# A change to a kernel

A Trainium2 kernel in raw Bass. Each change is traced through the code before it is run; then its result is given, and at the end why.

## The inputs

The reference program's inputs, by name, type and shape:

~~~text
x: float32 [128, 64, 1024]
itok_B_0_7: int32 [128]
itok_B_2182_4065: int32 [128]
itok_B_78_3631: int32 [128]
_lenS: int32 [128]
L0_cond_W_sess: float32 [8, 64, 128]
L0_cond_b_sess: float32 [8, 128]
L0_cond_W2: float32 [128, 64]
L0_cond_b2: float32 [64]
L1_cond_log_dt: float32 [64]
L1_cond_C: float32 [64, 64, 2]
L1_cond_log_A_real: float32 [64, 64]
L1_cond_A_imag: float32 [64, 64]
L1_cond_D: float32 [64]
~~~

## The kernel

This version passes the check below. Parts that the changes do not touch are left out, as marked.

~~~python
import math
from contextlib import ExitStack
import concourse.bass as bass
from concourse import mybir
ALU = mybir.AluOpType
ACT = mybir.ActivationFunctionType
AX_X = mybir.AxisListType.X
F32 = mybir.dt.float32
F16 = mybir.dt.float16
I32 = mybir.dt.int32
P = 128
SCALE = 256.0
UNSCALE = 1.0 / (SCALE * SCALE)
MAGIC = 12582912.0
TWO_PI_PARTS = (6.28125, 0.0019353071795864769)
LN2_PARTS = (0.693359375, -2.12194440054691e-04)
PI_BELOW = 3.1415925
LOWEST = -87.0
TWICE_SIN_HALF = (1.0176144365843791e-08, -3.095157979216937e-06, 0.0005208156304236139, -0.04166664486098041,
                  0.999999995696675)
COS_HALF = (-2.543995175047166e-10, 9.671914653951473e-08, -2.1700562699592253e-05, 0.0026041647592272,
            -0.12499999838779512, 0.9999999997790227)
# ... lines 23 to 39 left out
):
    B, H, T = x.shape
    S, _, HID = W_sess.shape
    N = A_imag.shape[1]
    assert B == P and HID == P and 2 * H == P and 2 * N == P
    HALF = T // 2
    PAIRS = B // 2
    NB = T // P
    CHUNK = 256
    CHUNKS = T // CHUNK
    PER = CHUNK // P
    TA = TB = 16
    BASES = (1, 4, 16, 64, 256)
    assert TA * TB == CHUNK and HALF == 512 and CHUNKS == 4 and PER == 2
    KROW = CHUNK + P
    S_SCALE = 16.0
    C_SCALE = SCALE * SCALE / S_SCALE
    x1_dram = nc.dram_tensor("x1_scratch", (H, B, T), F32).ap()
    k_dram = nc.dram_tensor("k_bounce", (H, CHUNK), F32).ap()
    k_scratch = nc.dram_tensor("k_halves", (2, H, KROW), F16)
    halves_dram = k_scratch.ap()
    NX = 8
    NW = 12
    XS = 12
    XO = XS - NX
    NS = 4
    NT = 4
    KG = 4
    HG = H // KG
    AHEAD = 3
    with ExitStack() as ctx:
        def sb(name, shape, dt):
            return ctx.enter_context(nc.sbuf_tensor(name, shape, dt))
        def sem(name):
            return ctx.enter_context(nc.semaphore(name))
        psum = ctx.enter_context(nc.psum_tensor("psum", [P, 8, HALF], F32))
# ... lines 76 to 110 left out
        tab_k = sb("tab_k", [P, 5, H], F32)
        pow_c = sb("pow_c", [P, 4, 4, H], F32)
        pow_s = sb("pow_s", [P, 4, 4, H], F32)
        pow_t = sb("pow_t", [P, 4, H], F32)
        near_c = sb("near_c", [P, H, TB + 1], F32)
        near_s = sb("near_s", [P, H, TB + 1], F32)
        far_c = sb("far_c", [P, H, TA], F32)
        far_s = sb("far_s", [P, H, TA], F32)
        outer = sb("outer", [P, H, TA], F32)
        far_u = sb("far_u", [P, H, 2, TA], F32)
        far_v = sb("far_v", [P, H, 2, TA], F32)
# ... lines 122 to 132 left out
        d_col = sb("d_col", [H, 1], F32)
        xt = sb("xt", [P, XS, T], F32)
        xs = sb("xs", [P, NS, 2, T], F16)
        hid = sb("hid", [P, 2, 2, T], F32)
# ... lines 137 to 166 left out
        s_wsplit = sem("s_wsplit")
        s_par2 = sem("s_par2")
        s_parT = sem("s_parT")
        s_abs2 = sem("s_abs2")
        s_re = sem("s_re")
        s_inv = sem("s_inv")
        s_pool = sem("s_pool")
        s_parC = sem("s_parC")
        s_trig = sem("s_trig")
        s_gmat = sem("s_gmat")
        s_kmm = sem("s_kmm")
        s_kraw = sem("s_kraw")
        s_kbounce = sem("s_kbounce")
        s_krow = sem("s_krow")
        s_ksplit = sem("s_ksplit")
        s_kstored = sem("s_kstored")
        x_loaded = [sem(f"x_loaded{n}") for n in range(XS)]
        w_loaded = [sem(f"w_loaded{n}") for n in range(NW)]
        x1_stored = [sem(f"x1_stored{n}") for n in range(XS)]
        hi_by_act = sem("hi_by_act")
        hi_by_dve = sem("hi_by_dve")
        x_split = sem("x_split")
        h_ready = sem("h_ready")
        gelu_done = sem("gelu_done")
        o_ready = sem("o_ready")
        x1_ready = sem("x1_ready")
        t_loaded = [sem(f"t_loaded{n}") for n in range(NT)]
        c_loaded = [sem(f"c_loaded{n}") for n in range(NX)]
        out_stored = [sem(f"out_stored{n}") for n in range(NX)]
        c_last = sem("c_last")
        turned = sem("turned")
        u_hi_done = sem("u_hi_done")
        u_split = sem("u_split")
        conv_done = sem("conv_done")
        y_scaled = sem("y_scaled")
        out_ready = sem("out_ready")
        mask_ready = sem("mask_ready")
        gen_parts = sem("gen_parts")
        gen_made = sem("gen_made")
        gen_turned = sem("gen_turned")
        in_hi_done = sem("in_hi_done")
        in_split = sem("in_split")
        out_hi_done = sem("out_hi_done")
        out_split = sem("out_split")
        turn_made = sem("turn_made")
        state_made = sem("state_made")
        state_hi_done = sem("state_hi_done")
        state_split = sem("state_split")
        act_passed = sem("act_passed")
        pool_passed = sem("pool_passed")
        dve_passed = sem("dve_passed")
        tmp_done = sem("tmp_done")
        def hid_banks(s, j):
            at = 2 * (s % 2) if j == 0 else 4
            return psum[:, at:at + 2, :]
        mlp_banks = psum[:, 6:8, :]
        def flat(banks):
            return banks.rearrange("p a n -> p (a n)")
        def turn_bank(q):
            return psum[:, q, :]
        def y_bank(h, half):
            return psum[:, 2 + 2 * (h % 2) + half, :]
        def state_bank(c):
            at = 0 if c < 2 else B
            return psum[:, 6 if c == 0 else 7, at:at + B]
        in_bank = psum[:, 6, 0:CHUNK]
        mask = iota_t[:]
        small_col = {}
        def sm(name):
            if name not in small_col:
                small_col[name] = len(small_col)
            return small[:, small_col[name], :]
        kpsum = psum[:, 6, 0:HG * TB].rearrange("p (h b) -> p h b", b=TB)
        TRIG_PAIR = 8
        K_PAIR = 48
        SPLIT_PAIR = 56
        TOEP_PAIR = 59
        SHARE_PAIR = 40
        CSTEPS = H // NX
        EARLY = 2
        def parts_of(h):
            return 5 if h == 0 else 6 if h < EARLY else 2 if h < PARTED else 1
        PARTED = 5
        def by_dve(p):
            return p >= SHARE_PAIR and p % 2 == 1
        def act_halves(p):
            return p + 1 if p < SHARE_PAIR else SHARE_PAIR + (p - SHARE_PAIR) // 2 + 1
        def dve_halves(p):
            return (p - SHARE_PAIR) // 2 + 1
        def stored(p):
            return x1_stored[p % XS], 32 * (p // XS + 1)
        def load_rows(queue, h, begin, end):
            queue.dma_start(xt[begin:end, XO + h, :], x1_dram[h, begin:end, :]).then_inc(c_loaded[h], 16)
        block = ctx.enter_context(nc.Block())
        @block.sync
        def _(sp):
            for n, src in enumerate((channel_counts, session_ids, seq_lens)):
                sp.dma_start(ids_i[:, n, :], src.rearrange("(a b) -> a b", a=1)).then_inc(s_ids, 16)
            def load_x(p):
                sp.dma_start(xt[:, p % XS, :], x[2 * p:2 * p + 2].rearrange("b c t -> (b c) t")).then_inc(x_loaded[p % XS], 16)
            def store_x1(p):
                for j in range(2):
                    sp.dma_start(x1_dram[:, 2 * p + j:2 * p + j + 1, :].rearrange("c b t -> (c b) t"),
                                 xt[j * H:(j + 1) * H, p % XS, :]).then_inc(x1_stored[p % XS], 16)
            w_flat = w_tab[:].rearrange("p s h d -> p (s h d)")
            def offsets(at, n):
                _, values = nc.values_load_multi_w_load_instructions(
                    w_offset[0:1, 1, at:at + n], engines=[mybir.EngineType.SP],
                    min_val=0, max_val=(S - 1) * 2 * HID,
                    skip_runtime_bounds_check_because="w_offset is clamped to the table where it is made")
                return values
            def load_w(p, at):
                sp.dma_start(w_second[H:P, p % NW, :, :].rearrange("p h d -> p (h d)"),
                             w_flat[:, bass.ds(at, 2 * HID)]).then_inc(w_loaded[p % NW], 16)
            def stage1():
                for p in range(PAIRS):
                    if p % NX == 1 and p + NW - 1 < PAIRS:
                        at = offsets(p + NW - 1, min(NX, PAIRS - (p + NW - 1)))
                    if p == TRIG_PAIR:
                        store_zeros()
                    if p == K_PAIR + 2:
                        store_turned()
                    if p == K_PAIR + 4:
                        load_turned()
                    sp.wait_ge(x1_ready, 2 * p + 2)
                    if PAIRS - 4 <= p < PAIRS - 2:
                        for h in range(EARLY):
                            copy_rows(h, p)
                    store_x1(p)
                    q = p + XS - 2
                    if p >= 2 and q < PAIRS:
                        sp.wait_ge(*stored(q - XS))
                        load_x(q)
                    if p >= 1 and p + NW - 1 < PAIRS:
                        load_w(p + NW - 1, at[(p - 1) % NX])
                    if p == SPLIT_PAIR + 1:
                        store_kernel()
                    if TOEP_PAIR <= p < TOEP_PAIR + 2:
                        if p == TOEP_PAIR:
                            sp.wait_ge(s_kstored, 64)
                        load_toeplitz(p - TOEP_PAIR, p - TOEP_PAIR)
                    if p == PAIRS - 3:
                        for n in range(PAIRS - NX, PAIRS - 4):
                            sp.wait_ge(*stored(n))
                        for h in range(EARLY):
                            load_rows(sp, h, 2 * (PAIRS - NX), 2 * (PAIRS - 4))
                    if p == PAIRS - 1:
                        for h in range(EARLY + 1, PARTED):
                            load_rows(sp, h, 0, 2 * (PAIRS - NX))
            def store_turned():
                sp.wait_ge(s_kraw, 1)
                for g in range(KG):
                    sp.dma_start(k_dram[g * HG:(g + 1) * HG].rearrange("h (a b) -> a h b", b=TB),
                                 k_raw[g * 32:g * 32 + TA]).then_inc(s_kbounce, 16)
            def load_turned():
                sp.wait_ge(s_kbounce, 16 * KG)
                sp.dma_start(k_rows[:], k_dram).then_inc(s_krow, 16)
            def store_kernel():
                sp.wait_ge(s_ksplit, 1)
                for half, src in enumerate((k_hi, k_lo)):
                    sp.dma_start(halves_dram[half, :, 0:CHUNK], src[:]).then_inc(s_kstored, 16)
            def store_zeros():
                sp.wait_ge(s_zeros, 1)
                for half in range(2):
                    sp.dma_start(halves_dram[half, :, CHUNK:KROW], zeros16[:]).then_inc(s_kstored, 16)
            def load_toeplitz(h, slot):
                row = halves_dram[:, bass.ds(h, 1), :]
                sp.dma_start(toep[:, slot % NT, :, :], bass.AP(k_scratch, row.offset, [[1, P], [H * KROW, 2], [1, CHUNK]])
                             ).then_inc(t_loaded[slot % NT], 16)
            def copy_rows(h, p):
                sp.dma_start(xt[2 * p:2 * p + 2, XO + h, :], xt[h:H + h + 1:H, p % XS, :]).then_inc(c_loaded[h], 16)
            load_x(0)
            for ap, src in ((par[:, 0:N], log_A_real), (par[:, N:2 * N], A_imag),
                            (par[:, 2 * N:4 * N], C.rearrange("h n z -> h (n z)")), (ex[:, 0, :], log_dt.partition_broadcast(P))):
                sp.dma_start(ap, src).then_inc(s_par, 16)
            load_x(1)
            sp.wait_ge(s_offset, 1)
            at = offsets(0, NX)
            load_x(2)
            sp.dma_start(w2_sb[:], W2).then_inc(s_small, 16)
            sp.wait_ge(s_wsplit, 1)
            load_w(0, at[0])
            for j in range(2):
                sp.dma_start(b2_col[j * H:(j + 1) * H, :], b2.rearrange("(s a) -> s a", a=1)).then_inc(s_small, 16)
            load_w(1, at[1])
            sp.dma_start(d_col[:], D.rearrange("(s a) -> s a", a=1)).then_inc(s_small, 16)
            load_w(2, at[2])
            for p in range(3, NX):
                load_x(p)
                load_w(p, at[p])
            sp.dma_start(len_i[:], conv_lens.rearrange("(b a) -> b a", a=1)).then_inc(s_lens, 16)
            at = offsets(NX, NW - NX)
            for p in range(NX, NW):
                load_x(p)
                load_w(p, at[p - NX])
            stage1()
            def load_channel(h, slot):
                sp.dma_start(xt[:, XO + slot, :], x1_dram[bass.ds(h, 1)].rearrange("a b t -> (a b) t")).then_inc(c_loaded[slot], 16)
            def store_out(h, slot):
                sp.dma_start(out[:, bass.ds(h, 1), :].rearrange("b a t -> (b a) t"), xt[:, XO + slot, :]).then_inc(out_stored[slot], 16)
            def stage2_step(i, first, last):
                for s in range(NX):
                    h = i * NX + s
                    if last and s == NX - 1:
                        for half in range(2):
                            sp.wait_ge(out_ready, 2 * h + 1 + half)
                            cols = slice(half * HALF, (half + 1) * HALF)
                            sp.dma_start(out[:, h, cols], xt[:, XO + s, cols]).then_inc(out_stored[s], 16)
                    else:
                        sp.wait_ge(out_ready, 2 * h + 2)
                        store_out(h, s)
                    if not (last and s > 0) and not (first and s == 0):
                        nxt = (s + NX - 1) % NX
                        sp.wait_ge(out_stored[nxt], 16 * (i + (1 if s > 0 else 0)))
                        load_channel(h + NX - 1, nxt)
                    if not (last and s + NT >= NX):
                        load_toeplitz(h + NT, s)
            for p in range(PAIRS - 4, PAIRS):
                sp.wait_ge(*stored(p))
            for h in range(EARLY, PARTED):
                load_rows(sp, h, 2 * (PAIRS - NX), 2 * PAIRS)
            for h in range(PARTED, NX):
                load_channel(h, h)
                if h - PARTED < NT - 2:
                    load_toeplitz(h - PARTED + 2, h - PARTED + 2)
            stage2_step(0, True, False)
            with sp.Fori(1, CSTEPS - 1) as i:
                stage2_step(i, False, False)
            stage2_step(CSTEPS - 1, False, True)
            for s in range(NX):
                sp.wait_ge(out_stored[s], 16 * (CSTEPS + (1 if s == NX - 1 else 0)))
        @block.gpsimd
        def _(pool):
            nc.gpsimd.iota(iota_t[:], pattern=[[1, T]], base=0, channel_multiplier=0,
                           allow_small_or_imprecise_dtypes=True).then_inc(s_iota, 1)
            for n, base in enumerate(BASES):
                nc.gpsimd.memset(times[:, n:n + 1], float(base)).then_inc(s_iota, 1)
            nc.gpsimd.iota(part_index[:], pattern=[[0, 1]], base=0, channel_multiplier=1,
                           allow_small_or_imprecise_dtypes=True).then_inc(s_iota, 1)
            nc.gpsimd.memset(ident[:], 0.0).then_inc(s_ident0, 1)
            pool.wait_ge(s_ident0, 1)
            nc.gpsimd.affine_select(out=ident[:], in_=ident[:], compare_op=ALU.not_equal, fill=1.0, base=0,
                                    pattern=[[-1, P]], channel_multiplier=1).then_inc(s_ident, 1)
            done = [0]
            def link(ins):
                done[0] += 1
                ins.then_inc(s_pool, 1)
                pool.wait_ge(s_pool, done[0])
            mul = lambda o, a, b: nc.gpsimd.tensor_tensor(o, a, b, ALU.mult)
            add = lambda o, a, b: nc.gpsimd.tensor_tensor(o, a, b, ALU.add)
            sub = lambda o, a, b: nc.gpsimd.tensor_tensor(o, a, b, ALU.subtract)
            line = lambda o, a, m, c: nc.gpsimd.tensor_scalar(o, a, m, c, ALU.mult, ALU.add)
            shifted = lambda o, a, c, m: nc.gpsimd.tensor_scalar(o, a, c, m, ALU.add, ALU.mult)
            scaled = lambda o, a, m: nc.gpsimd.tensor_scalar(o, a, m, 1.0, ALU.mult, ALU.mult)
            pool.wait_ge(s_parC, 1)
            pool.wait_ge(s_par, 64)
            link(scaled(ex[:, 1, :], parT[:, 0, :], 1.0))
            v = ex[:]
            k = expo[:, 0:2, :]
            acc = expo[:, 2:4, :]
            link(line(k, v, 1.0 / math.log(2.0), MAGIC))
            link(shifted(k, k, -MAGIC, 1.0))
            for part in LN2_PARTS:
                link(scaled(acc, k, -part))
                link(add(v, v, acc))
            link(line(acc, v, 1.0 / math.factorial(7), 1.0 / math.factorial(6)))
            for n in range(5, -1, -1):
                link(mul(acc, acc, v))
                link(shifted(acc, acc, 1.0 / math.factorial(n), 1.0))
            link(shifted(v.bitcast(I32), k, 127.0, float(1 << 23)))
            link(mul(ex[:], acc, v))
            dt, rate = ex[:, 0, :], ex[:, 1, :]
            a_im, c_re, c_im = parT[:, 1, :], parT[:, 2, :], parT[:, 3, :]
            mul(sm("im"), a_im, dt)
            scaled(sm("a_re"), rate, -1.0)
            mul(sm("aim2"), a_im, a_im)
            link(mul(sm("abs2"), rate, rate))
            add(sm("abs2"), sm("abs2"), sm("aim2")).then_inc(s_abs2, 1)
            mul(sm("re"), sm("a_re"), dt).then_inc(s_re, 1)
            pool.wait_ge(s_re, 1)
            def over_times(v):
                return (v.unsqueeze(1).to_broadcast([P, 5, H]), times[:].unsqueeze(2).to_broadcast([P, 5, H]))
            mul(tab_re[:], *over_times(sm("re")))
            link(mul(tab_im[:], *over_times(sm("im"))))
            link(line(tab_k[:], tab_im[:], 1.0 / (2.0 * math.pi), MAGIC))
            link(nc.gpsimd.tensor_scalar(tab_k[:], tab_k[:], -MAGIC, -TWO_PI_PARTS[0], ALU.add, ALU.mult))
            link(add(tab_im[:], tab_im[:], tab_k[:]))
            link(scaled(tab_k[:], tab_k[:], TWO_PI_PARTS[1] / TWO_PI_PARTS[0]))
            link(add(tab_im[:], tab_im[:], tab_k[:]))
            link(nc.gpsimd.tensor_scalar(tab_im[:], tab_im[:], PI_BELOW, -PI_BELOW, ALU.min, ALU.max))
            def polynomial(o, a, factors):
                link(line(o, a, factors[0], factors[1]))
                for c in factors[2:]:
                    link(mul(o, o, a))
                    link(shifted(o, o, c, 1.0))
            turns = outer[:].rearrange("p h x -> p (h x)")[:, 0:5 * H].rearrange("p (k h) -> p k h", h=H)
            link(mul(tab_k[:], tab_im[:], tab_im[:]))
            polynomial(tab_c[:], tab_k[:], TWICE_SIN_HALF)
            link(mul(tab_c[:], tab_c[:], tab_im[:]))
            polynomial(turns, tab_k[:], COS_HALF)
            link(mul(tab_im[:], tab_c[:], turns))
            link(nc.gpsimd.tensor_scalar(tab_re[:], tab_re[:], LOWEST, 0.0, ALU.max, ALU.min))
            link(line(tab_k[:], tab_re[:], 1.0 / math.log(2.0), MAGIC))
            link(shifted(tab_k[:], tab_k[:], -MAGIC, 1.0))
            for part in LN2_PARTS:
                link(scaled(turns, tab_k[:], -part))
                link(add(tab_re[:], tab_re[:], turns))
            polynomial(turns, tab_re[:], [1.0 / math.factorial(n) for n in range(7, -1, -1)])
            link(shifted(tab_re[:].bitcast(I32), tab_k[:], 127.0, float(1 << 23)))
            link(mul(tab_re[:], turns, tab_re[:]))
            scaled(ident2[:], ident[:, 0:N], 1.0)
            nc.gpsimd.memset(pow_c[:, :, 3, :], 1.0)
            link(nc.gpsimd.memset(pow_s[:, :, 3, :], 0.0))
            link(add(ident2[:], ident2[:], ident[:, N:P]))
            scaled(sm("sin"), tab_im[:, 0, :], 1.0)
            link(mul(tab_c[:], tab_c[:], tab_c[:]))
            link(scaled(sm("sin2"), tab_c[:, 0, :], 0.25))
            mul(tab_im[:], tab_im[:], tab_re[:])
            link(line(tab_c[:], tab_c[:], -0.5, 1.0))
            link(mul(tab_c[:], tab_c[:], tab_re[:]))
            one_c, one_s = tab_c[:, 0:4, :], tab_im[:, 0:4, :]
            scaled(pow_c[:, :, 2, :], one_c, 1.0)
            link(scaled(pow_s[:, :, 2, :], one_s, 1.0))
            for k in (1, 0):
                less_c, less_s = pow_c[:, :, k + 1, :], pow_s[:, :, k + 1, :]
                mul(pow_c[:, :, k, :], less_c, one_c)
                mul(pow_t[:], less_s, one_s)
                link(mul(pow_s[:, :, k, :], less_s, one_c))
                link(sub(pow_c[:, :, k, :], pow_c[:, :, k, :], pow_t[:]))
                link(mul(pow_t[:], less_c, one_s))
                link(add(pow_s[:, :, k, :], pow_s[:, :, k, :], pow_t[:]))
            def spread(dst_c, dst_s, base):
                shape = [P, H // 4, 4, 4]
                quarters = [slice(q * (H // 4), (q + 1) * (H // 4)) for q in range(4)]
                by_low = lambda t, hs: t[:, base, :, hs].rearrange("p k h -> p h k").unsqueeze(2).to_broadcast(shape)
                by_high = lambda t, hs: t[:, base + 1, :, hs].rearrange("p k h -> p h k").unsqueeze(3).to_broadcast(shape)
                split = lambda t, hs: t[:, hs].rearrange("p h (x y) -> p h x y", y=4)
                for a, b, dst, join in ((pow_c, pow_s, dst_c, sub), (pow_s, pow_c, dst_s, add)):
                    for hs in quarters:
                        mul(split(dst, hs), by_low(a, hs), by_high(pow_c, hs))
                        ins = mul(split(outer, hs), by_low(b, hs), by_high(pow_s, hs))
                    link(ins)
                    for hs in quarters:
                        ins = join(dst[:, hs], dst[:, hs], outer[:, hs])
                    link(ins)
            def in_quarters(op, *operands):
                for q in range(4):
                    ins = op(*(v[:, q * (H // 4):(q + 1) * (H // 4)] for v in operands))
                return ins
            def by_halves(dst, top, bottom, sign):
                link(in_quarters(lambda o, a: scaled(o, a, 1.0), dst[0:N], top[0:N]))
                link(in_quarters(lambda o, a: scaled(o, a, sign), dst[N:P], bottom[N:P]))
            spread(near_c[:, :, 1:], near_s[:, :, 1:], 0)
            scaled(near_c[:, :, 0], tab_c[:, 2, :], 1.0)
            link(scaled(near_s[:, :, 0], tab_im[:, 2, :], 1.0))
            by_halves(emat[:], near_c[:, :, 1:], near_s[:, :, 1:], 1.0)
            spread(far_c[:], far_s[:], 2)
            pool.wait_ge(s_inv, 1)
            link(mul(sm("em1"), sm("inv_t"), sm("t_step")))
            line(sm("cos"), sm("sin2"), -2.0, 1.0)
            link(line(sm("exp"), sm("em1"), 2.0, 1.0))
            mul(sm("er"), sm("em1"), sm("cos"))
            link(mul(sm("ei"), sm("exp"), sm("sin")))
            sub(sm("er"), sm("er"), sm("sin2"))
            link(scaled(sm("ei"), sm("ei"), 0.5))
            scaled(sm("inv"), sm("inv"), 4.0)
            mul(sm("zr"), sm("er"), sm("a_re"))
            mul(sm("zr2"), sm("ei"), a_im)
            mul(sm("zi"), sm("ei"), sm("a_re"))
            link(mul(sm("zi2"), sm("er"), a_im))
            add(sm("zr"), sm("zr"), sm("zr2"))
            link(sub(sm("zi"), sm("zi"), sm("zi2")))
            mul(sm("zr"), sm("zr"), sm("inv"))
            link(mul(sm("zi"), sm("zi"), sm("inv")))
            mul(sm("er"), c_re, sm("zr"))
            mul(sm("zr2"), c_im, sm("zi"))
            mul(sm("ei"), c_re, sm("zi"))
            link(mul(sm("zi2"), c_im, sm("zr")))
            sub(sm("er"), sm("er"), sm("zr2"))
            link(add(sm("ei"), sm("ei"), sm("zi2")))
            negated = lambda o, a, m: nc.gpsimd.tensor_scalar(o, a, m, -1.0, ALU.mult, ALU.mult)
            scaled(sm("p_top"), sm("er"), is_top[:, 0:1])
            negated(sm("q_top"), sm("ei"), is_top[:, 0:1])
            negated(sm("gp"), sm("ei"), is_bottom[:, 0:1])
            link(negated(sm("gq"), sm("er"), is_bottom[:, 0:1]))
            add(sm("gp"), sm("gp"), sm("p_top"))
            link(add(sm("gq"), sm("gq"), sm("q_top")))
            per_mode = lambda t: sm(t).unsqueeze(2).to_broadcast([P, H, TA])
            for dst, first, second, join in ((far_u[:, :, 0, :], "gp", "gq", add), (far_v[:, :, 0, :], "gq", "gp", sub)):
                in_quarters(mul, dst, far_c[:], per_mode(first))
                link(in_quarters(mul, outer[:], far_s[:], per_mode(second)))
                ins = in_quarters(join, dst, dst, outer[:])
                if join is add:
                    ins.then_inc(s_gmat, 1)
                    pool.wait_ge(s_gmat, 1)
                else:
                    link(ins)
            by_halves(far_u[:, :, 1, :], far_c[:], far_s[:], 1.0)
            link(in_quarters(lambda o, a: scaled(o, a, -1.0), far_v[0:N, :, 1, :], far_s[0:N]))
            link(in_quarters(lambda o, a: scaled(o, a, 1.0), far_v[N:P, :, 1, :], far_c[N:P]))
            whole_c, whole_s = tab_c[:, 4, :], tab_im[:, 4, :]
            scaled(turn_c[:, 0, :], whole_c, is_top[:, 0:1])
            scaled(turn_t[:, 0, :], whole_s, is_bottom[:, 0:1])
            scaled(turn_c[:, 1, :], whole_s, is_top[:, 0:1])
            link(scaled(turn_t[:, 1, :], whole_c, is_bottom[:, 0:1]))
            sub(turn_c[:, 0, :], turn_c[:, 0, :], turn_t[:, 0, :])
            link(add(turn_c[:, 1, :], turn_c[:, 1, :], turn_t[:, 1, :]))
            link(scaled(turn_c[:], turn_c[:], C_SCALE))
            link(scaled(turn_hl[:, :, 0, :].rearrange("p h k -> p k h"), turn_c[:], 1.0))
            link(scaled(turn_t[:], turn_hl[:, :, 0, :].rearrange("p h k -> p k h"), 1.0))
            link(sub(turn_hl[:, :, 1, :].rearrange("p h k -> p k h"), turn_c[:], turn_t[:]))
            pool.wait_ge(s_small, 64)
            pool.wait_ge(s_krow, 16)
            last = k_rows[:, CHUNK - 1:CHUNK]
            link(line(d_col[:], d_col[:], 1.0, 1.0))
            link(add(last, last, d_col[:]))
            link(scaled(k_rows[:], k_rows[:], SCALE))
            link(scaled(k_hi[:], k_rows[:], 1.0))
            sub(k_lo[:], k_rows[:], k_hi[:]).then_inc(s_ksplit, 1)
            def make_tables(i, s, first):
                h = i * NX + s
                at = s % 2
                shape = [P, 2, TA, TB]
                def near(t):
                    row = t[:, bass.ds(h, 1), 0:TB]
                    return bass.AP(row.tensor, row.offset, [row.ap[0], [1, 2], [0, TA], [1, TB]])
                far = lambda t: t[:, bass.ds(h, 1), :, :].rearrange("p a w x -> p (a w) x").unsqueeze(3).to_broadcast(shape)
                square = lambda t: t.rearrange("p w (x y) -> p w x y", y=TB)
                if not (first and s < 2):
                    pool.wait_ge(gen_turned, h - 1)
                    pool.wait_ge(out_split, h - 1)
                if not (first and s == 0):
                    pool.wait_ge(gen_made, h)
                parts = [slice(w, w + 1) for w in range(2)] if first and s < 2 else [slice(0, 2)]
                for w in parts:
                    mul(square(gen[:, at])[:, w], far(far_u)[:, w], near(near_c)[:, w])
                    ins = mul(square(gen_t[:])[:, w], far(far_v)[:, w], near(near_s)[:, w])
                ins.then_inc(gen_parts, 1)
                pool.wait_ge(gen_parts, h + 1)
# ... lines 606 to 611 left out
                mul(turn_tab[:, at].rearrange("p f (k n) -> p (f k) n", n=N),
                    turn_hl[:, bass.ds(h, 1)].rearrange("p a f k -> p (a f k)").unsqueeze(2).to_broadcast([P, 4, N]),
                    ident2[:].unsqueeze(1).to_broadcast([P, 4, N])).then_inc(turn_made, 1)
                pool.wait_ge(gen_made, h + 1)
                pool.sem_inc(pool_passed, 1)
                scaled(out_tab[:, at, 0, :], gen[:, at, 0, :], C_SCALE).then_inc(out_hi_done, 1)
            for s in range(NX):
                make_tables(0, s, True)
# ... lines 620 to 623 left out
        def _(act):
            act.dma_start(ws_raw[:], W_sess.rearrange("s c d -> c s d")).then_inc(s_wraw, 16)
            act.dma_start(bs_sb[:], b_sess).then_inc(s_bs, 16)
            def split_hi(p):
                act.wait_ge(x_loaded[p % XS], 16 * (p // XS + 1))
                if p >= NS:
                    act.wait_ge(h_ready, p - NS + 1)
                act.sem_inc(act_passed, 1)
                nc.scalar.activation(xs[:, p % NS, 0, :], xt[:, p % XS, :], ACT.Copy,
                                     scale=channel_scale[:, p:p + 1]).then_inc(hi_by_act, 1)
            def evacuate_kernel():
                act.wait_ge(s_kmm, 1)
                nc.scalar.activation(k_raw[:], kpsum, ACT.Copy).then_inc(s_kraw, 1)
            def stage1(begin, end):
                for p in range(begin, end):
# ... lines 639 to 641 left out
                    for j in (1, 0):
                        act.sem_inc(act_passed, 1)
                        nc.scalar.activation(hid[:, p % 2, j, :], flat(hid_banks(p, j)), ACT.Gelu,
                                             bias=bias_all[:, 2 * p + j:2 * p + j + 1],
                                             scale=UNSCALE).then_inc(gelu_done, 1)
                        if p == K_PAIR and j == 1:
                            evacuate_kernel()
                    if p + AHEAD < PAIRS and not by_dve(p + AHEAD):
                        split_hi(p + AHEAD)
                    if p == PAIRS - 4:
                        for n in range(PAIRS - XS, PAIRS - NX):
                            act.wait_ge(*stored(n))
                    if PAIRS - 4 <= p < PAIRS - 4 + EARLY + 1:
                        load_rows(act, p - (PAIRS - 4), 0, 2 * (PAIRS - NX))
            def copy_last_rows():
                for p in (PAIRS - 2, PAIRS - 1):
                    act.wait_ge(x1_ready, 2 * p + 2)
                    for h in range(EARLY):
                        done = c_last if h == 0 and p == PAIRS - 1 else c_loaded[h]
                        act.dma_start(xt[2 * p:2 * p + 2, XO + h, :], xt[h:H + h + 1:H, p % XS, :]).then_inc(done, 16)
            act.wait_ge(s_zeros, 1)
            nc.scalar.activation(warm[:], zeros16[:, 0:1], ACT.Gelu)
# ... lines 664 to 674 left out
            def split_u(i, s, q):
                h = i * NX + s
                act.wait_ge(turned, 2 * h + q + 1)
                act.sem_inc(act_passed, 1)
                nc.scalar.activation(u_hi[:, s % 2, q * (NB // 2):(q + 1) * (NB // 2), :].rearrange("p k b -> p (k b)"),
                                     turn_bank(q), ACT.Copy, scale=SCALE).then_inc(u_hi_done, 1)
            def split_in(i, s):
                h = i * NX + s
                act.wait_ge(gen_turned, h + 1)
                nc.scalar.activation(in_tab[:, s % 2, 0].rearrange("p k m -> p (k m)"), in_bank, ACT.Copy,
                                     scale=SCALE).then_inc(in_hi_done, 1)
            def split_state(h, c):
                act.wait_ge(state_made, 3 * h + c + 1)
                nc.scalar.activation(state[:, c, 0, :], state_bank(c), ACT.Copy,
                                     scale=S_SCALE * UNSCALE).then_inc(state_hi_done, 1)
            def unscale(h, s, half):
                act.wait_ge(conv_done, 2 * h + 2 - half)
                nc.scalar.activation(y_bank(s, half), y_bank(s, half), ACT.Copy, scale=UNSCALE).then_inc(y_scaled, 1)
# ... lines 693 to 721 left out
        def _(dve):
            chain = [0]
            def link(ins):
                chain[0] += 1
                ins.then_inc(s_chain, 1)
                dve.wait_ge(s_chain, chain[0])
            V = nc.vector
# ... lines 729 to 743 left out
            cnt_all, sid_all, seq_all = (psum[:, 3, n * B:(n + 1) * B] for n in range(3))
            of_pair = lambda t, j: t[j * H:(j + 1) * H, :].rearrange("p (n j) -> p n j", j=2)[:, :, j]
            for j in range(2):
                q = slice(j * H, (j + 1) * H)
                ins = V.tensor_scalar(channel_scale[q, :], of_pair(cnt_all, j), chan_of_part[q, 0:1], SCALE,
                                      ALU.is_gt, ALU.mult)
# ... lines 750 to 753 left out
            def spread_parameters():
                dve.wait_ge(s_par, 64)
                c_parts = par[:, 2 * N:4 * N].rearrange("h (n z) -> h n z", z=2)
                for k, v in enumerate((par[:, 0:N], par[:, N:2 * N], c_parts[:, :, 0], c_parts[:, :, 1])):
                    ins = V.tensor_copy(par2[:, k], v.unsqueeze(1).to_broadcast([H, 2, N]))
                ins.then_inc(s_par2, 1)
            def take_parameters():
                dve.wait_ge(s_parT, 1)
                V.tensor_copy(parT[:], psum[:, 6, 0:4 * H].rearrange("p (k h) -> p k h", k=4)).then_inc(s_parC, 1)
            def find_shortest():
                link(V.tensor_reduce(seq_min[:, 0:1], ids_f[:, 2, :], AX_X, ALU.min))
                link(V.tensor_copy(seq_min_i[:], seq_min[:, 0:1]))
            def reciprocals():
                dve.wait_ge(s_abs2, 1)
                dve.wait_ge(s_trig, 1)
                link(V.tensor_scalar(sm("one_minus_t"), sm("t_step"), -1.0, 1.0, ALU.mult, ALU.add))
                V.reciprocal(sm("inv"), sm("abs2"))
                V.reciprocal(sm("inv_t"), sm("one_minus_t")).then_inc(s_inv, 1)
            def split_hi(p):
                dve.wait_ge(h_ready, p - NS + 1)
                dve.wait_ge(x_loaded[p % XS], 16 * (p // XS + 1))
                dve.sem_inc(dve_passed, 1)
                V.tensor_scalar(xs[:, p % NS, 0, :], xt[:, p % XS, :], channel_scale[:, p:p + 1], None,
                                ALU.mult).then_inc(hi_by_dve, 1)
            def split_lo(p):
                if by_dve(p):
                    dve.wait_ge(hi_by_dve, dve_halves(p))
                else:
                    dve.wait_ge(hi_by_act, act_halves(p))
                V.scalar_tensor_tensor(out=xs[:, p % NS, 1, :], in0=xt[:, p % XS, :],
                                       scalar=channel_scale[:, p:p + 1], in1=xs[:, p % NS, 0, :],
                                       op0=ALU.mult, op1=ALU.subtract).then_inc(x_split, 1)
            def add_mlp(p, masked):
                s = p % XS
                if not masked:
                    for half in range(2):
                        cols = slice(half * HALF, (half + 1) * HALF)
                        dve.wait_ge(o_ready, 2 * p + half + 1)
                        V.scalar_tensor_tensor(out=xt[:, s, cols], in0=mlp_banks[:, half, :], scalar=b2_col[:, 0:1],
                                               in1=xt[:, s, cols], op0=ALU.add, op1=ALU.add).then_inc(x1_ready, 1)
                    return
                dve.wait_ge(o_ready, 2 * p + 2)
                if p > 0:
# ... lines 797 to 804 left out
            def stage1(masked):
                for p in range(PAIRS):
                    if p == TRIG_PAIR:
                        reciprocals()
                    if p + AHEAD < PAIRS:
                        if by_dve(p + AHEAD):
                            split_hi(p + AHEAD)
                        split_lo(p + AHEAD)
                    add_mlp(p, masked)
            def split_u(i, s, q):
                h = i * NX + s
                blocks = slice(q * (NB // 2), (q + 1) * (NB // 2))
                dve.wait_ge(u_hi_done, 2 * h + q + 1)
                V.scalar_tensor_tensor(out=u_lo[:, s % 2, blocks, :].rearrange("p k b -> p (k b)"),
                                       in0=turn_bank(q), scalar=SCALE,
                                       in1=u_hi[:, s % 2, blocks, :].rearrange("p k b -> p (k b)"),
                                       op0=ALU.mult, op1=ALU.subtract).then_inc(u_split, 1)
            def split_in(i, s):
                h = i * NX + s
                dve.wait_ge(in_hi_done, h + 1)
                V.scalar_tensor_tensor(out=in_tab[:, s % 2, 1].rearrange("p k m -> p (k m)"), in0=in_bank, scalar=SCALE,
                                       in1=in_tab[:, s % 2, 0].rearrange("p k m -> p (k m)"),
                                       op0=ALU.mult, op1=ALU.subtract).then_inc(in_split, 1)
            def split_out(i, s):
                h = i * NX + s
                dve.wait_ge(out_hi_done, h + 1)
                dve.sem_inc(dve_passed, 1)
                V.scalar_tensor_tensor(out=out_tab[:, s % 2, 1, :], in0=gen[:, s % 2, 0, :], scalar=C_SCALE,
                                       in1=out_tab[:, s % 2, 0, :], op0=ALU.mult, op1=ALU.subtract).then_inc(out_split, 1)
            def split_state(h, c):
                dve.wait_ge(state_hi_done, 3 * h + c + 1)
                V.scalar_tensor_tensor(out=state[:, c, 1, :], in0=state_bank(c), scalar=S_SCALE * UNSCALE,
                                       in1=state[:, c, 0, :], op0=ALU.mult, op1=ALU.subtract).then_inc(state_split, 1)
            def finish(h, s, half):
                dve.wait_ge(y_scaled, 2 * h + 2 - half)
                dve.sem_inc(dve_passed, 1)
                y = y_bank(s, half)
                backwards = bass.AP(y.tensor, y.offset + HALF - 1, [y.ap[0], [-1, HALF]])
                cols = slice((1 - half) * HALF, (2 - half) * HALF)
                V.copy_predicated(xt[:, XO + s % NX, cols], mask[:, cols].bitcast(I32), backwards).then_inc(out_ready, 1)
            def step2(i, first, last):
# ... lines 846 to 904 left out
        def _(pe):
            M = nc.tensor.matmul
            def keep_busy(n):
                for _ in range(n):
                    M(psum[:, 0, 0:P], zeros16[:], zeros16[:], start=True, stop=True)
# ... lines 910 to 918 left out
            def turn_parameters():
                pe.wait_ge(s_par2, 1)
                pe.wait_ge(s_ident, 1)
                for k in range(4):
                    ins = nc.tensor.transpose(psum[:, 6, k * H:(k + 1) * H], par2[:, k].rearrange("h a n -> h (a n)"),
                                              ident[0:H, 0:H])
                ins.then_inc(s_parT, 1)
            w_flat = w_tab[:].rearrange("p s h d -> p (s h d)")
            def offsets(i):
                _, values = nc.values_load_multi_w_load_instructions(
                    w_offset[0:1, 0, bass.ds(i * NX, NX)], engines=[mybir.EngineType.PE],
                    min_val=0, max_val=(S - 1) * 2 * HID,
                    skip_runtime_bounds_check_because="w_offset is clamped to the table where it is made")
                return values
            def hidden(p, at):
                pe.wait_ge(w_loaded[p % NW], 16 * (p // NW + 1))
# ... lines 935 to 937 left out
                for bank in range(2):
                    cols = slice(bank * HALF, (bank + 1) * HALF)
                    for n, (weight, half) in enumerate(((0, 0), (0, 1), (1, 0))):
                        M(hid_banks(p, 0)[:, bank, :], w_flat[:, bass.ds(at + weight * HID, HID)],
# ... lines 942 to 945 left out
            def output(p):
                pe.wait_ge(gelu_done, 2 * p + 2)
                for bank in range(2):
                    if p > 0:
                        pe.wait_ge(x1_ready, 2 * p - 1 + bank)
                    for j in range(2):
                        ins = M(mlp_banks[j * H:(j + 1) * H, bank, :], w2_sb[:],
                                hid[:, p % 2, j, bank * HALF:(bank + 1) * HALF], start=True, stop=True)
                    ins.then_inc(o_ready, 1)
            def kernel_products():
                pe.wait_ge(s_gmat, 1)
                pe.wait_ge(x1_ready, 2 * K_PAIR - 2)
                for n in range(HG):
                    for g in range(KG):
                        h = g * HG + n
                        ins = M(kpsum[g * 32:g * 32 + TA, n, :], far_u[:, h, 0, :], emat[:, h, :], start=True, stop=True)
                ins.then_inc(s_kmm, 1)
            def stage1():
                for p in range(PAIRS):
# ... lines 965 to 967 left out
                    if p == 1:
                        pe.wait_ge(s_small, 64)
                        pe.wait_ge(s_parC, 1)
                    if p == K_PAIR:
                        kernel_products()
                        pe.wait_ge(s_kraw, 1)
# ... lines 974 to 981 left out
            def turn(i, s, q, first):
                h = i * NX + s
                if q == 0:
                    pe.wait_ge(c_loaded[s], 16 * (i + parts_of(s)))
                if not (first and s == 0):
                    pe.wait_ge(u_split, 2 * h - 1 + q)
                for b in range(NB // 2):
                    k = q * (NB // 2) + b
                    ins = nc.tensor.transpose(turn_bank(q)[:, b * P:(b + 1) * P], xt[:, XO + s, k * P:(k + 1) * P], ident[:])
                ins.then_inc(turned, 1)
            def turn_first(q):
                rows = 2 * (PAIRS - 1)
                if q == 0:
                    pe.wait_ge(c_loaded[0], 16 * parts_of(0))
                for b in range(NB // 2):
                    k = q * (NB // 2) + b
                    block = slice(k * P, (k + 1) * P)
                    nc.tensor.transpose(turn_bank(q)[:, b * P:b * P + rows], xt[0:rows, XO, block], ident[0:rows, 0:rows])
                    ins = M(turn_bank(q)[:, b * P + rows:(b + 1) * P], xt[:, (PAIRS - 1) % XS, block], ident[:, 0:H + 1:H],
                            start=True, stop=True)
                ins.then_inc(turned, 1)
            def turn_gen(i, s):
                h = i * NX + s
                pe.wait_ge(gen_made, h + 1)
                for b in range(PER):
                    ins = nc.tensor.transpose(in_bank[:, b * P:(b + 1) * P], gen[:, s % 2, 1, b * P:(b + 1) * P], ident[:])
                ins.then_inc(gen_turned, 1)
            TERMS = ((0, 0), (0, 1), (1, 0))
            u_halves = (u_hi, u_lo)
            def take_in(i, s, c):
# ... lines 1012 to 1015 left out
                elif c == 1:
                    pe.wait_ge(turn_made, h + 1)
                else:
                    pe.wait_ge(u_split, 2 * h + 2)
                    pe.wait_ge(state_split, 3 * h + 2)
# ... lines 1021 to 1030 left out
            def chunk_of_y(s, c):
                at = CHUNK * (1 - c % 2)
                return y_bank(s, 1 - c // 2)[:, at:at + CHUNK]
            def own(i, s, c, first):
                h = i * NX + s
                if c == 0:
                    pe.wait_ge(t_loaded[s % NT], 16 * (i * (NX // NT) + s // NT + 1))
                    if not (first and s < 2):
                        pe.wait_ge(out_ready, 2 * h - 2)
                y = chunk_of_y(s, c)
                for b in range(PER):
                    for n, (half, u) in enumerate(TERMS):
                        M(y[:, 0:CHUNK - b * P], u_halves[u][:, s % 2, PER * c + b, :], toep[:, s % NT, half, b * P:CHUNK],
                          start=c % 2 == 0 and b == 0 and n == 0, stop=False)
            def carried(i, s, c):
                h = i * NX + s
                if c == 1:
                    pe.wait_ge(out_split, h + 1)
                pe.wait_ge(state_split, 3 * h + c)
                for n, (half, u) in enumerate(TERMS):
                    ins = M(chunk_of_y(s, c), state[:, c - 1, u, :], out_tab[:, s % 2, half, :],
                            start=False, stop=c % 2 == 1 and n == 2)
                if c % 2 == 1:
                    ins.then_inc(conv_done, 1)
# ... lines 1055 to 1081 left out
_INS = ['x', 'itok_B_0_7', 'itok_B_2182_4065', 'itok_B_78_3631', '_lenS', 'L0_cond_W_sess', 'L0_cond_b_sess',
        'L0_cond_W2', 'L0_cond_b2', 'L1_cond_log_dt', 'L1_cond_C', 'L1_cond_log_A_real', 'L1_cond_A_imag', 'L1_cond_D']
_OUTS = [((128, 64, 1024), 'float32')]
def kernel(**inputs):
# ... lines 1086 to 1091 left out
    for name in _INS:
        a = _np.ascontiguousarray(inputs[name])
        arrays[f"in_{name}_dram"] = a
        args.append(nc.dram_tensor(f"in_{name}_dram", a.shape, _mybir.dt.from_np(a.dtype), kind="ExternalInput").ap())
    for i, (shape, dtype) in enumerate(_OUTS):
        dt = _mybir.dt.from_np(_np.dtype(dtype))
        args.append(nc.dram_tensor(f"out_{i}_dram", shape, dt, kind="ExternalOutput").ap())
    build_cond_residual(nc, *args)
    r = _run(nc, [arrays], core_ids=[0])
    got = tuple(r.results[0][f"out_{i}_dram"] for i in range(len(_OUTS)))
    return got[0]
~~~

## The check

Each version is built for the chip and then run in the instruction-level simulator with its race detector on. The run must end, and the outputs must be finite and agree with the reference within bounds. A version can fail by a data race, a semaphore race, a deadlock, NaN or inf, wrong values, a read of memory that it has not written, or a refusal by the build. The simulator fills memory that was never written with NaN and refuses most reads of bytes that still belong to an earlier tile.

## Change 1, to the kernel above

~~~diff
--- before.py
+++ after.py
@@ -238,15 +238,15 @@
             return small[:, small_col[name], :]
         kpsum = psum[:, 6, 0:HG * TB].rearrange("p (h b) -> p h b", b=TB)
         TRIG_PAIR = 8
-        K_PAIR = 48
-        SPLIT_PAIR = 56
+        K_PAIR = 51
+        SPLIT_PAIR = 55
         TOEP_PAIR = 59
         SHARE_PAIR = 40
         CSTEPS = H // NX
         EARLY = 2
         def parts_of(h):
-            return 5 if h == 0 else 6 if h < EARLY else 2 if h < PARTED else 1
-        PARTED = 5
+            return NX if h == 0 else NX + 1 if h < EARLY else 2 if h < PARTED else 1
+        PARTED = 4
         def by_dve(p):
             return p >= SHARE_PAIR and p % 2 == 1
         def act_halves(p):
@@ -284,15 +284,20 @@
                         at = offsets(p + NW - 1, min(NX, PAIRS - (p + NW - 1)))
                     if p == TRIG_PAIR:
                         store_zeros()
+                    if p == K_PAIR:
+                        store_turned()
                     if p == K_PAIR + 2:
-                        store_turned()
-                    if p == K_PAIR + 4:
                         load_turned()
                     sp.wait_ge(x1_ready, 2 * p + 2)
-                    if PAIRS - 4 <= p < PAIRS - 2:
+                    if PAIRS - NX + 2 <= p < PAIRS - 2:
                         for h in range(EARLY):
                             copy_rows(h, p)
                     store_x1(p)
+                    if p == PAIRS - NX + 1:
+                        for h in range(EARLY):
+                            sp.wait_ge(*stored(PAIRS - XS + h))
+                            for n in (p - 1, p):
+                                copy_rows(h, n)
                     q = p + XS - 2
                     if p >= 2 and q < PAIRS:
                         sp.wait_ge(*stored(q - XS))
@@ -305,11 +310,6 @@
                         if p == TOEP_PAIR:
                             sp.wait_ge(s_kstored, 64)
                         load_toeplitz(p - TOEP_PAIR, p - TOEP_PAIR)
-                    if p == PAIRS - 3:
-                        for n in range(PAIRS - NX, PAIRS - 4):
-                            sp.wait_ge(*stored(n))
-                        for h in range(EARLY):
-                            load_rows(sp, h, 2 * (PAIRS - NX), 2 * (PAIRS - 4))
                     if p == PAIRS - 1:
                         for h in range(EARLY + 1, PARTED):
                             load_rows(sp, h, 0, 2 * (PAIRS - NX))
@@ -385,6 +385,8 @@
                 sp.wait_ge(*stored(p))
             for h in range(EARLY, PARTED):
                 load_rows(sp, h, 2 * (PAIRS - NX), 2 * PAIRS)
+            for n in range(EARLY):
+                sp.wait_ge(c_loaded[n], 16 * parts_of(n))
             for h in range(PARTED, NX):
                 load_channel(h, h)
                 if h - PARTED < NT - 2:
@@ -496,18 +498,22 @@
                 link(mul(pow_t[:], less_c, one_s))
                 link(add(pow_s[:, :, k, :], pow_s[:, :, k, :], pow_t[:]))
             def spread(dst_c, dst_s, base):
-                shape = [P, H // 4, 4, 4]
-                quarters = [slice(q * (H // 4), (q + 1) * (H // 4)) for q in range(4)]
-                by_low = lambda t, hs: t[:, base, :, hs].rearrange("p k h -> p h k").unsqueeze(2).to_broadcast(shape)
-                by_high = lambda t, hs: t[:, base + 1, :, hs].rearrange("p k h -> p h k").unsqueeze(3).to_broadcast(shape)
-                split = lambda t, hs: t[:, hs].rearrange("p h (x y) -> p h x y", y=4)
+                shape = [P, H // 2, 3, 3]
+                halves = [slice(q * (H // 2), (q + 1) * (H // 2)) for q in range(2)]
+                by_low = lambda t, hs: t[:, base, 0:3, hs].rearrange("p k h -> p h k").unsqueeze(2).to_broadcast(shape)
+                by_high = lambda t, hs: t[:, base + 1, 0:3, hs].rearrange("p k h -> p h k").unsqueeze(3).to_broadcast(shape)
+                square = lambda t, hs: t[:, hs].rearrange("p h (x y) -> p h x y", y=4)
+                inner = lambda t, hs: square(t, hs)[:, :, 0:3, 0:3]
+                every = slice(0, H)
                 for a, b, dst, join in ((pow_c, pow_s, dst_c, sub), (pow_s, pow_c, dst_s, add)):
-                    for hs in quarters:
-                        mul(split(dst, hs), by_low(a, hs), by_high(pow_c, hs))
-                        ins = mul(split(outer, hs), by_low(b, hs), by_high(pow_s, hs))
+                    for hs in halves:
+                        mul(inner(dst, hs), by_low(a, hs), by_high(pow_c, hs))
+                        ins = mul(inner(outer, hs), by_low(b, hs), by_high(pow_s, hs))
                     link(ins)
-                    for hs in quarters:
-                        ins = join(dst[:, hs], dst[:, hs], outer[:, hs])
+                    scaled(square(dst, every)[:, :, 3, :], a[:, base].rearrange("p k h -> p h k"), 1.0)
+                    scaled(square(dst, every)[:, :, 0:3, 3], a[:, base + 1, 0:3].rearrange("p k h -> p h k"), 1.0)
+                    for hs in halves:
+                        ins = join(inner(dst, hs), inner(dst, hs), inner(outer, hs))
                     link(ins)
             def in_quarters(op, *operands):
                 for q in range(4):
~~~

### Trace

1. The hunks in order.
- Constants: `K_PAIR` 48 to 51, `SPLIT_PAIR` 56 to 55, `parts_of` to NX / NX + 1 for channels 0 / 1, `PARTED` 5 to 4. They touch bank 6 (`kpsum`), `c_loaded` and the kernel-row chain.
- SP stage 1: `store_turned` at p = 51, `load_turned` at p = 53. `copy_rows` now runs for p = 58..61, plus a block at p = 57 that waits `stored(52)` and `stored(53)` and copies pairs 56 and 57.
- SP stage 1: the block at p = 61 (waits on `stored(56..59)`, then `load_rows` of rows 112:120) is removed.
- SP before stage 2: waits on `c_loaded[0]` and `c_loaded[1]` are added.
- Pool `spread`: products over a 3x3 inner block in halves of H, edges copied by `scaled`. It touches `near_*`, `far_*`, `outer`, `pow_*`.

2. `spread`, values. `pow_c[:, :, 3, :]` is 1.0 and `pow_s[:, :, 3, :]` is 0.0, so index 3 is the zeroth power. `by_low` varies over y and `by_high` over x. At x = 3 the cosine is low_c * 1 - low_s * 0 = low_c and the sine is low_s. Both are `a[:, base]`, which is what the first `scaled` writes for all four y. At y = 3, x = 0..2, the result is the high factor, `a[:, base + 1, 0:3]`, for `a` = `pow_c` and `a` = `pow_s` alike. The 9 + 4 + 3 = 16 elements are all written once. Values are unchanged.

3. `spread`, shapes and order. The inner operands are [P, 32, 3, 3], four dims as before, and the edge copies are [P, 64, 4] and [P, 64, 3]. For `near_c[:, :, 1:]` the h stride is 17, and the split of 16 into 4x4 leaves steps 4 and 1. The joins read only inner elements, after `link(ins)` on the last product. Each Pool core keeps its own 16 partitions, and the operations do not cross partitions. The trailing `link(ins)` follows the edge copies. No stale part of `outer` is read, because the join uses `inner(outer, hs)`.

4. Kernel rows moved to 51. `kernel_products` waits `x1_ready` >= 2*51 - 2 = 100, so pair 49 has been read out of bank 6. Could `sp.wait_ge(s_kraw, 1)` at SP p = 51, placed before `store_x1(51)`, close a cycle? ACT makes `s_kraw` after its first GELU of pair 51. By SP p = 50 the loads reach q = 60 and the weights reach pair 61, so PE and ACT need nothing more from SP to reach pair 51. PE's own wait `s_kraw` is met by ACT. The left-out lines of PE `stage1` and ACT `stage1` fix the exact place, but the same relation is indexed by `K_PAIR` throughout. No printed line closes a cycle.

5. The rest of that chain. `load_turned` at p = 53 waits 16*KG = 64 on `s_kbounce`. Pool then needs `s_krow` and `s_small`. `store_kernel` at p = 56 waits `s_ksplit`, made by Pool with no wait on later SP work. `s_kstored` reaches 4*16 = 64 (two zero stores, two kernel stores) before the wait at p = 59. It closes.

6. Early copies: is slot 4 or 5 still owned by an older pair? 52 % 12 = 4 and 53 % 12 = 5. At p = 57, h = 0 waits `stored(52)` = (`x1_stored[4]`, 160), and h = 1 waits `stored(53)` = (`x1_stored[5]`, 160), each before its first copy. The sources are pairs 56 and 57 in slots 8 and 9, finished by `x1_ready` >= 116. The destination rows 112:116 are disjoint from ACT's rows 0:112. Pairs 58..61 follow, each after its own `x1_ready`. It closes.

7. Counts for `c_loaded`. Channel 0: six SP copies (56..61), one ACT `load_rows`, one ACT copy of pair 62, while pair 63 increments `c_last`. That is 8 = NX. Channel 1: 6 + 1 + 2 = 9 = NX + 1. Channel 2: ACT `load_rows` at p = 62 plus the SP tail, 2. Channel 3: SP at p = 63 plus the tail, 2. Channels 4..7: one `load_channel` each. SP waits 128 and 144, and reloads of channels 0 and 1 come only later. No count is short and no later increment can satisfy these waits early.

8. ACT's waits. ACT waits `stored(52..55)` at p = 60. SP's `load_rows(sp, 3, 0, 112)` at p = 63 follows `x1_ready` >= 128, which depends on later GELUs of ACT, after those waits. Slot 7 (pair 55) and DRAM rows 0:112 are therefore ordered.

9. The removed block carried `for n in range(PAIRS - NX, PAIRS - 4): sp.wait_ge(*stored(n))`, that is pairs 56, 57, 58, 59 on `x1_stored[8..11]` at 160 each. Does another wait cover them? The load loop waits `stored(q - XS)` = `stored(p - 2)` only while p + 10 < 64, so up to `stored(51)`. The p = 57 block covers 52 and 53. ACT covers 52..55. The tail `for p in range(PAIRS - 4, PAIRS)` covers 60..63, on `x1_stored[0..3]`. None names 56..59.

10. What runs after that tail: `for h in range(EARLY, PARTED): load_rows(sp, h, 2 * (PAIRS - NX), 2 * PAIRS)` with h = 2, 3. It reads `x1_dram[h, 112:128, :]`. Rows 112:120 are written by `store_x1(56)` .. `store_x1(59)`, for all 64 channels. No printed wait stands between these DRAM writes and this DRAM read.

11. Could queue order or the new `c_loaded` waits stand in? The Trainium skill's DMA page states that two DMAs through the same engine are not ordered, that an earlier one may not have finished writing, and that the completion semaphore is the ordering available. The `c_loaded` waits prove that the SBUF-to-SBUF copies are complete. They say nothing of the separate store DMAs, whose increments go to `x1_stored[8..11]`. Waiting on the later stores 60..63 does not serve either: the same page says completion is not FIFO per issuing engine.

12. The next lines widen the exposure. `load_channel(4, 4)` writes `xt[:, 8, :]`, the source of `store_x1(56)`, and `load_channel(5..7)` write slots 9..11, the sources of stores 57..59. The new `c_loaded` waits protect the copies that read those slots, but not the stores reading them. `load_channel` also reads rows 112:120 of DRAM. The partly omitted ACT, PE and DVE lines cannot be read. No printed path brings these four completions back to SP.

13. Weighing. The table rewrite, the counts and the earlier kernel chain hold. The removed waits leave stores of pairs 56..59 unordered with `load_rows` of channels 2 and 3 (DRAM) and then with `load_channel(4..7)` (SBUF and DRAM). The missing ordering is on every schedule, even where the stores happen to land first and values stay right. The forecast is a data race reported first at `load_rows(sp, 2, 112, 128)` against those stores.

Verdict before the run: it fails with a data race (chance of passing: 13 in 100).

### Result

The version passed the check.

## Why change 1 passed

A near version failed with a data race:

~~~text
RaceCondition: Single-core race (core 0)
WRITE(xt) without proper synchronization with prior op READ(xt) that updates x1_stored4 to 160, but this WRITE only waited on x1_stored4 >= 128. Both are SDMA packets (numbered per (queue, engine) ring, over the whole run, in the order their producers registered them): prior is packets on HWDGE queue of SP (qSPDynamicHW) engines 0,1,2,3,4,5,6,7,8,9,10,11,12,13,14,15 (#248 on engine 0); current is packets on HWDGE queue of SP (qSPDynamicHW) engines 0,1 (#259 on engine 0): the two DMAs spray these bytes over their engines differently (or the simulator does not know which engine moves which byte  [cut]
[cut]
~~~

From that version to this one:

~~~diff
--- before.py
+++ after.py
@@ -290,8 +290,13 @@
                         load_turned()
                     sp.wait_ge(x1_ready, 2 * p + 2)
-                    if PAIRS - NX <= p < PAIRS - 2:
+                    if PAIRS - NX + 2 <= p < PAIRS - 2:
                         for h in range(EARLY):
                             copy_rows(h, p)
                     store_x1(p)
+                    if p == PAIRS - NX + 1:
+                        for h in range(EARLY):
+                            sp.wait_ge(*stored(PAIRS - XS + h))
+                            for n in (p - 1, p):
+                                copy_rows(h, n)
                     q = p + XS - 2
                     if p >= 2 and q < PAIRS:
~~~

Rows of pairs 56 and 57 are copied into slots 4 and 5, which pairs 52 and 53 used earlier. `sp.wait_ge(*stored(PAIRS - XS + h))` waits for `x1_stored[4]` or `x1_stored[5]` at 160 before the first copy into that slot. The near version lacked it: its message names `x1_stored4` at 160, waited only to 128, the value `load_x(52)` needed. The writer runs on engines 0 and 1, as a two-row copy would, while the earlier read spans all 16. The pair is likely `copy_rows(0, 56)` against `store_x1(52)`.

Removing the waits on `stored(56..59)` is safe because SP still waits on `stored(60)` to `stored(63)` before the tail loads. Each half of `store_x1` moves 64 rows, so k = 16. The deciding rule is on the Trainium skill's DMA page: an engine's semaphore increment lands only after every earlier write from that engine. The later full counts, on the same 16 engines, therefore cover the earlier stores, both their DRAM writes and their slot reads. The added `c_loaded` waits reach 128 and 144, so the copies out of slots 8 to 11 are finished before `load_channel` refills them.

On a chip. No chip run of this version is shown, and a pass in the simulator leaves that open.

The trace in hindsight. Step 11 went wrong: "Waiting on the later stores 60..63 does not serve either". It took "not FIFO per issuing engine" as general. The page's case is a later k = 1 DMA that says nothing about the other 15 engines of an earlier k = 16 one; here both have k = 16. Counting the 64 rows in `xt[j * H:(j + 1) * H, p % XS, :]` and reading the strongly ordered increment rule would have shown coverage. Step 9 looked only for waits naming pairs 56 to 59, and step 10 therefore wrongly said "No printed wait stands between these DRAM writes and this DRAM read": the tail waits on 60 to 63 do. Step 12 wrongly left their slot reads open, and step 13 wrongly called the missing order certain on every schedule. The alleged DRAM and SBUF races are not in the passing version. Step 6 correctly closed the risk that the near run exposed, and the counts of step 7 hold.

To carry over. When a completion wait is removed from a stream of DMAs, compare the queues and the engine sets before calling it a race: a later full count covers earlier DMAs of the same queue whose engines are all among its own. When a copy on fewer engines is moved ahead, check that its slot's previous store is waited on.
